# A change to a kernel

A Trainium2 kernel in raw Bass. Each change is traced through the code before it is run; then its result is given, and at the end why.

## The inputs

The reference program's inputs, by name, type and shape:

~~~text
x: float32 [8, 128, 256]
ctx_2048: float32 [8, 128, 256]
mask_Bx1x2048_fk1: float32 [8, 1, 256]
L0_attn_Wq: float32 [256, 2048]
L0_attn_Wk: float32 [256, 2048]
L0_attn_Wv: float32 [256, 4096]
L0_attn_Wo: float32 [4096, 256]
L0_attn_Wa: float32 [256, 16]
L0_attn_Wb: float32 [256, 16]
L0_attn_qcw: float32 [2048, 4]
L0_attn_qcb: float32 [2048]
L0_attn_kcw: float32 [2048, 4]
L0_attn_kcb: float32 [2048]
L0_attn_vcw: float32 [4096, 4]
L0_attn_vcb: float32 [4096]
L0_xattn_Wq: float32 [128, 128]
L0_xattn_bq: float32 [128]
L0_xattn_Wk: float32 [128, 128]
L0_xattn_bk: float32 [128]
L0_xattn_Wv: float32 [128, 128]
L0_xattn_bv: float32 [128]
L0_ffn_router_w: float32 [8, 256]
L0_ffn_shared_gate: float32 [176, 256]
L0_ffn_shared_up: float32 [176, 256]
L0_ffn_shared_down: float32 [256, 176]
L0_ffn_w_gate: float32 [8, 176, 256]
L0_ffn_w_up: float32 [8, 176, 256]
L0_ffn_w_down: float32 [8, 256, 176]
~~~

## The kernel

This version passes the check below. Parts that the changes do not touch are left out, as marked.

~~~python
from contextlib import ExitStack
import numpy as np
import concourse.bass as bass
from concourse import mybir
F32, F16, BF16 = mybir.dt.float32, mybir.dt.float16, mybir.dt.bfloat16
ACT = mybir.ActivationFunctionType
ALU = mybir.AluOpType
AX = mybir.AxisListType
P = 128
B, T, H = 8, 128, 256
CH = H // P
HK, DK, VE = 16, 128, 256
TAPS = 4
TILES = 2 + VE // P
G = 2
NB = B // G
TOK = NB * T
STEPS = HK * G
LOOPS = STEPS // 4 - 2
LEVELS = 7
XH, XD = 16, 8
NE, NI, NIH = 8, 176, 88
WSCALE = 64.0
NEG = -1e30
EPS = 1e-5
XBIG = 1e6 * XD ** 0.5 / WSCALE
# ... lines 27 to 56 left out
    def __init__(self, i, c):
        self.i, self.c = i, c
    def at(self, d):
        return Step(self.i, self.c + d)
    def valid(self):
        return self.i is not None or 0 <= self.c < STEPS
    def count(self, per, upto):
        return per * self.c + upto if self.i is None else self.i * (4 * per) + (per * self.c + upto)
    @property
    def head(self):
        return self.c // 2 if self.i is None else self.i * 2 + self.c // 2
    @property
    def group(self):
        return self.c % 2
def need(eng, sem, value):
    if isinstance(value, int) and value <= 0:
        return
    eng.wait_ge(sem, value)
def slots(eng, slot):
    for c in range(-2, 4):
        slot(Step(None, c))
    with eng.Fori(0, LOOPS) as i:
        for c in range(4, 8):
            slot(Step(i, c))
    for c in range(4 + 4 * LOOPS, STEPS + 1):
        slot(Step(None, c))
def build(nc, d, out):
    with ExitStack() as whole:
        def sem(name):
            return whole.enter_context(nc.semaphore(name))
        def sb(name, shape, dt, ctx=whole):
            return ctx.enter_context(nc.sbuf_tensor(name, shape, dt))
        bank = [whole.enter_context(nc.psum_tensor(f"bank{n}", [P, 512], F32)) for n in range(4)]
        quad = whole.enter_context(nc.psum_tensor("quad", [P, 4, 512], F32))
# ... lines 91 to 113 left out
        def lb(name, shape, dt):
            return sb(name, shape, dt, loop)
# ... lines 116 to 120 left out
        levels = lb("levels", [P, LEVELS, P], F16)
# ... lines 122 to 144 left out
        n2m = lb("n2m", [P, 2, NB], F32)
        lnn = lb("lnn", [P, 2, NB], F32)
# ... lines 147 to 149 left out
        rows = lb("rows", [P, P], BF16)
        decay = lb("decay", [P, NB, 2, T], F32)
        lm = lb("lm", [P, 4, NB, 2, T], F32)
        ct = lb("ct", [P, 4, LEVELS, NB, T], F16)
# ... lines 154 to 157 left out
        x0f = lb("x0f", [P, NB, T], F32)
        r16 = lb("r16", [P, NB, T], F16)
        y0s = lb("y0s", [P, NB, T], F16)
        pt = lb("pt", [P, NB, T], F32)
# ... lines 162 to 164 left out
        def xb_(name, shape, dt):
            return sb(name, shape, dt, xc)
# ... lines 167 to 188 left out
        def fb(name, shape, dt):
            return sb(name, shape, dt, ff)
# ... lines 191 to 219 left out
        gate_psum, gate_step, gate_act, cum_psum, gates_done = [sem(n) for n in ("gate_psum", "gate_step", "gate_act", "cum_psum", "gates_done")]
# ... lines 221 to 224 left out
        squared, norm_psum, norm_sb, norm_ln, rc_done, part_step, rows_psum, rows_sb = [sem(n) for n in (
            "squared", "norm_psum", "norm_sb", "norm_ln", "rc_done", "part_step", "rows_psum", "rows_sb")]
        exponent, decayed, kq_psum, lm_done, masked = [sem(n) for n in ("exponent", "decayed", "kq_psum", "lm_done", "masked")]
        t1b_psum, t1b_sb, uxb_psum, uxb_sb = [sem(n) for n in ("t1b_psum", "t1b_sb", "uxb_psum", "uxb_sb")]
        t1c_psum, t1c_sb, uxc_psum, uxc_sb = [sem(n) for n in ("t1c_psum", "t1c_sb", "uxc_psum", "uxc_sb")]
        x0_full, res_psum, res_sb, y0_psum, y0_sb, y_psum, y_sb, out_psum, added = [sem(n) for n in (
            "x0_full", "res_psum", "res_sb", "y0_psum", "y0_sb", "y_psum", "y_sb", "out_psum", "added")]
# ... lines 232 to 234 left out
         xq_stack, xk_stack, xv_done, xmax_psum, xmax, xsplit, xrow_psum, xq_full, xe_psum, xe_sb, xo_psum, xo_step, xt2_psum, v9_ones,
         ) = [sem(n) for n in (
             "xln_ready", "xq_psum", "xk_psum", "xv_psum", "xq_sb", "xk_sb", "xv_sb", "xq_masked", "xk_masked", "xq_high", "xk_high",
             "xq_tmp", "xk_tmp", "xq_stack", "xk_stack", "xv_done", "xmax_psum", "xmax", "xsplit", "xrow_psum", "xq_full", "xe_psum",
             "xe_sb", "xo_psum", "xo_step", "xt2_psum", "v9_ones")]
        (ft_psum, ft_sb, ftb_sb, lg_psum, lg_sb, lg_max, lg_exp, route, sh_psum, sh_sig, sh_h, eg_psum, eg_sig, eg_h, sd_psum, de_psum,
         acc_step) = [sem(n) for n in (
             "ft_psum", "ft_sb", "ftb_sb", "lg_psum", "lg_sb", "lg_max", "lg_exp", "route", "sh_psum", "sh_sig", "sh_h", "eg_psum",
             "eg_sig", "eg_h", "sd_psum", "de_psum", "acc_step")]
        ubank = [bank[0], bank[1]]
        ebank = [bank[2], bank[3]]
        bt, bx, ctk, cx = [quad[:, n, :] for n in range(4)]
        rowsp = ebank[0][:].bitcast(BF16)[:, 0:P]
        normp = ebank[1][:, 0:2 * NB]
        block = whole.enter_context(nc.Block())
        @block.sync
        def _(sp):
            for b in range(B):
                sp.dma_start(x1[:, b, :], x_in[:, b, :]).then_inc(x_loaded, 16)
            sp.dma_start(ident[:], d["ident"]).then_inc(consts_loaded, 16)
            sp.dma_start(tri[:], d["tri"]).then_inc(consts_loaded, 16)
            sp.dma_start(levels[:], d["levels"]).then_inc(consts_loaded, 16)
            sp.dma_start(wab[:, :, 0:HK], d["L0_attn_Wa"].rearrange("(c p) n -> p c n", p=P)).then_inc(consts_loaded, 16)
            sp.dma_start(wab[:, :, HK:], d["L0_attn_Wb"].rearrange("(c p) n -> p c n", p=P)).then_inc(consts_loaded, 16)
            sp.dma_start(cw[:], d["conv_w"]).then_inc(consts_loaded, 16)
# ... lines 260 to 268 left out
            def slot(k):
                a = k.at(2)
                if k.c % 2 == 0:
                    if k.i is None and k.c == -2:
                        load_w(0)
                        load_wo(0, 0)
                    nxt = k.at(4)
                    if nxt.valid():
                        need(sp, w_split, nxt.head)
                        load_w(nxt.head)
                        if nxt.c // 2 >= 2:
                            sp.wait_ge(z_psum, nxt.at(-4).count(2, 4))
                        load_wo(nxt.head, (nxt.c // 2) % 2)
            slots(sp, slot)
# ... lines 283 to 294 left out
        def _(pool):
# ... lines 296 to 302 left out
            g.memset(epsc[:], EPS).then_inc(eps_set, 1)
            pool.wait_ge(consts_loaded, 16 * 7)
            g.tensor_copy(ident16[:], ident[:]).then_inc(consts_cast, 1)
            g.tensor_copy(identb[:], ident[:]).then_inc(consts_cast, 1)
            g.tensor_scalar(ident64[:], ident[:], 64.0, None, ALU.mult).then_inc(consts_cast, 1)
            g.tensor_scalar(cw[:], cw[:], 1.0 / WSCALE, None, ALU.mult).then_inc(conv_scaled, 1)
            for dst, src in ((ctxs[:], d["ctx_2048"].rearrange("b p s -> p b s")), (wqs[:], d["xq"]), (wks[:], d["xk"]), (wvt[:], d["xv"]),
                             (bqs[:], d["xbq"]), (bks[:], d["xbk"]), (stackcol[:], d["stackcol"]),
# ... lines 311 to 316 left out
            def split(h, ring, user):
                if user is not None:
                    pool.wait_ge(proj, user.count(4, 8))
                    pool.wait_ge(tapped, user.count(12, 24))
                pool.wait_ge(w_loaded, h * 64 + 64)
                w = wraw[:].rearrange("p n c t -> p (n c t)")
                wh = whi[:, ring].rearrange("p n c t -> p (n c t)")
                g.tensor_tensor(w, w, c64[:].to_broadcast([P, TILES * CH * P]), ALU.mult).then_inc(w_high, 1)
                pool.wait_ge(w_high, h * 2 + 1)
                g.tensor_tensor(wh, w, zero[:].to_broadcast([P, TILES * CH * P]), ALU.add).then_inc(w_high, 1)
                g.tensor_copy(cwh[:, ring, :, 0:TAPS], cw[:, h]).then_inc(conv_set, 1)
                g.tensor_copy(cwh[:, ring, :, TAPS], cb[:, h]).then_inc(conv_set, 1)
                pool.wait_ge(w_high, h * 2 + 2)
                g.tensor_tensor(wlo[:, ring].rearrange("p n c t -> p (n c t)"), w, wh, ALU.subtract).then_inc(w_split, 1)
            pool.wait_ge(conv_scaled, 3)
            split(0, 0, None)
            def slot(k):
                b0 = k.at(1)
                if b0.valid():
                    r = b0.c % 2
                    pool.wait_ge(silu, b0.count(2, 1))
                    need(pool, norm_psum, b0.count(1, 0))
                    g.tensor_tensor(sq[:], kq[:, r], kq[:, r], ALU.mult).then_inc(squared, 1)
                    pool.wait_ge(rc_done, b0.count(2, 2))
                    need(pool, rows_psum, b0.count(1, 0))
                    g.tensor_tensor(parts[:, 0:12], rc[:], zero[:].to_broadcast([P, 12]), ALU.add).then_inc(part_step, 1)
                    pool.wait_ge(part_step, b0.count(4, 1))
                    g.tensor_tensor(rest[:], rc[:], parts[:, 0:12], ALU.subtract).then_inc(part_step, 1)
                    pool.wait_ge(part_step, b0.count(4, 2))
                    g.tensor_tensor(parts[:, 12:24], rest[:], zero[:].to_broadcast([P, 12]), ALU.add).then_inc(part_step, 1)
                    pool.wait_ge(part_step, b0.count(4, 3))
                    g.tensor_tensor(parts[:, 24:36], rest[:], parts[:, 12:24], ALU.subtract).then_inc(part_step, 1)
                if k.c % 2 == 0 and k.at(4).valid():
                    nxt = k.at(4)
                    first = k.i is None and k.c <= -2
                    split(nxt.head, (nxt.c // 2) % 2, None if first else nxt.at(-4))
                if b0.valid():
                    pool.wait_ge(lm_done, b0.count(2, 2))
                    need(pool, t1c_psum, b0.at(-4).count(6, 6))
                    for l in range(LEVELS):
                        g.tensor_tensor(ct[:, b0.c % 4, l], lm[:, b0.c % 4, :, 0, :],
                                        levels[:, l, :].unsqueeze(1).to_broadcast([P, NB, T]), ALU.mult).then_inc(masked, 1)
            slots(pool, slot)
            pool.wait_ge(added, STEPS * 2)
            g.memset(v9[:], 1.0).then_inc(v9_ones, 1)
            g.memset(mrow[:], 0.0).then_inc(v9_ones, 1)
            pool.wait_ge(xattn_loaded, 160)
            for b in range(B):
                mrowb = maskrow[:, b, :].unsqueeze(1).to_broadcast([P, 4, H])
                pool.wait_ge(xk_sb, 4 * b + 4)
                need(pool, xk_stack, b)
                g.tensor_tensor(km[:], kf[:], mrowb, ALU.mult).then_inc(xk_masked, 1)
                pool.wait_ge(xq_sb, 4 * b + 4)
                need(pool, xq_stack, b)
                g.tensor_tensor(qm[:], qf[:], mrowb, ALU.mult).then_inc(xq_masked, 1)
                pool.wait_ge(xk_high, b + 1)
                g.tensor_scalar(kt_[:], kh[:], stackcol[:, 2:3], stackcol[:, 4:5], ALU.mult, ALU.add).then_inc(xk_tmp, 1)
                pool.wait_ge(xq_high, b + 1)
                g.tensor_scalar(qt_[:], qh[:], stackcol[:, 0:1], None, ALU.mult).then_inc(xq_tmp, 1)
        def norm_act(act, n):
            act.wait_ge(aggr_done, B * (n + 1))
            if n == 0:
                act.wait_ge(eps_set, 1)
            nc.scalar.activation(lnv[:], mv[:, :, 1], ACT.Ln, bias=epsc[:, 0:1]).then_inc(lnvar_done, 1)
            act.wait_ge(lnvar_done, n + 1)
            nc.scalar.activation(rstd[:], lnv[:], ACT.Exp, scale=-0.5).then_inc(rstd_done, 1)
        @block.scalar
        def _(act):
            s = nc.scalar
            norm_act(act, 0)
            for b in range(B):
                act.wait_ge(xt_psum, b + 1)
                s.activation(xt[:, :, b * T:(b + 1) * T], bank[b % 2][:, 0:H].rearrange("p (c t) -> p c t", c=CH), ACT.Copy).then_inc(xt_full, 1)
                act.wait_ge(xt_full, b + 1)
                s.activation(xth[:, :, b * T:(b + 1) * T], xt[:, :, b * T:(b + 1) * T], ACT.Copy).then_inc(xt_high, 1)
            act.wait_ge(gate_step, 1)
            s.activation(ga[:], gz[:], ACT.Abs).then_inc(gate_act, 1)
            act.wait_ge(gate_act, 1)
            s.activation(ga[:], ga[:], ACT.Exp, scale=-1.0).then_inc(gate_act, 1)
            act.wait_ge(gate_act, 2)
            s.activation(ga[:], ga[:], ACT.Ln, bias=1.0).then_inc(gate_act, 1)
            def t1_copy(psum_sem, sb_sem, dst, src, st, upto):
                act.wait_ge(psum_sem, st.count(6, upto))
                s.activation(dst, src, ACT.Copy).then_inc(sb_sem, 1)
            def slot(k):
                a, b0, b, c = k.at(2), k.at(1), k, k.at(-1)
                def bcopy(level, hf):
                    if b.valid():
                        t1_copy(t1b_psum, t1b_sb, t1b[:, 2 * hf:2 * hf + 2], bt[:, 0:256].rearrange("p (j t) -> p j t", j=2), b, 2 * (level - 1) + hf + 1)
                def ccopy(level, hf):
                    if c.valid():
                        t1_copy(t1c_psum, t1c_sb, t1c[:, 2 * hf:2 * hf + 2], ctk[:, 0:256].rearrange("p (j t) -> p j t", j=2), c, 2 * (level - 4) + hf + 1)
                def zcopy(n):
                    if b.valid():
                        act.wait_ge(z_psum, b.count(2, n + 1))
                        need(act, out_psum, b.at(-2).count(2, 2))
                        s.activation(zz[:, b.c % 2, 2 * n:2 * n + 2], ubank[n][:].rearrange("p (j n) -> p j n", j=2), ACT.Copy).then_inc(z_sb, 1)
                def bias(n):
                    if a.valid():
                        act.wait_ge(proj, a.count(4, n + 1))
                        need(act, silu, a.count(2, 0 if n < 2 else 0))
                        if n == 0:
                            act.wait_ge(conv_set, a.head * 2 + 2)
                        s.activation(y[:, n], ubank[n % 2][:].rearrange("p (j t) -> p j t", j=NB), ACT.Identity,
                                     scale=cwh[:, (a.c // 2) % 2, n, TAPS - 1:TAPS],
                                     bias=cwh[:, (a.c // 2) % 2, n, TAPS:TAPS + 1]).then_inc(biased, 1)
                def exp(hf):
                    if b0.valid():
                        act.wait_ge(exponent, b0.count(2, hf + 1))
                        need(act, lm_done, b0.count(2, hf - 1))
                        s.activation(decay[:, 2 * hf:2 * hf + 2], ebank[hf][:].rearrange("p (j a t) -> p j a t", j=2, a=2), ACT.Exp).then_inc(decayed, 1)
                def x0copy(hf):
                    if c.valid():
                        js = slice(2 * hf, 2 * hf + 2)
                        act.wait_ge(uxc_sb, c.count(6, 5 + hf))
                        need(act, y0_psum, c.count(2, hf - 1))
                        s.activation(x0f[:, js], x0h[:, js], ACT.Copy).then_inc(x0_full, 1)
                def y0copy(hf):
                    if c.valid():
                        act.wait_ge(y0_psum, c.count(2, hf + 1))
                        s.activation(y0s[:, 2 * hf:2 * hf + 2], cx[:, 0:256].rearrange("p (j t) -> p j t", j=2), ACT.Copy, scale=1.0 / 64).then_inc(y0_sb, 1)
                def ycopy(hf):
                    if c.valid():
                        act.wait_ge(y_psum, c.count(2, hf + 1))
                        s.activation(pt[:, 2 * hf:2 * hf + 2], cx[:, 0:256].rearrange("p (j t) -> p j t", j=2), ACT.Copy).then_inc(y_sb, 1)
                ccopy(4, 0)
                zcopy(0)
                if b0.valid():
                    act.wait_ge(norm_sb, b0.count(1, 1))
                    s.activation(lnn[:], n2m[:], ACT.Ln).then_inc(norm_ln, 1)
                ccopy(4, 1)
                zcopy(1)
                bcopy(1, 0)
                ccopy(5, 0)
                bias(0)
                if b0.valid():
                    act.wait_ge(rows_psum, b0.count(1, 1))
                    s.activation(rows[:], rowsp, ACT.Copy).then_inc(rows_sb, 1)
                bcopy(1, 1)
                ccopy(5, 1)
                bcopy(2, 0)
                ccopy(6, 0)
                exp(0)
                bias(1)
                bcopy(2, 1)
                ccopy(6, 1)
                x0copy(0)
                exp(1)
                bcopy(3, 0)
                x0copy(1)
                bias(2)
                bcopy(3, 1)
                y0copy(0)
                bias(3)
                ycopy(0)
                y0copy(1)
                ycopy(1)
                if a.valid():
                    r = a.c % 2
                    act.wait_ge(tapped, a.count(12, 6))
                    need(act, kq_psum, a.at(-2).count(2, 2))
                    need(act, squared, a.count(1, -1))
                    s.activation(kq[:, r].rearrange("p j a t -> p a j t"), y[:, 0:2], ACT.Silu).then_inc(silu, 1)
                    act.wait_ge(tapped, a.count(12, 12))
                    need(act, z_psum, a.at(-2).count(2, 2))
                    s.activation(vt[:, r], y[:, 2:4].rearrange("p a j t -> p a (j t)"), ACT.Silu).then_inc(silu, 1)
            slots(act, slot)
            norm_act(act, 1)
            act.wait_ge(xattn_loaded, 160)
            def xproj(b):
                for gq in range(4):
                    act.wait_ge(xk_psum, 4 * b + gq + 1)
                    need(act, xk_masked, b)
                    s.activation(kf[:, gq], bank[gq % 2][:, 0:H], ACT.Identity, bias=bks[:, gq:gq + 1]).then_inc(xk_sb, 1)
                for gq in range(4):
                    act.wait_ge(xq_psum, 4 * b + gq + 1)
                    need(act, xq_masked, b)
                    s.activation(qf[:, gq], bank[gq % 2][:, 0:H], ACT.Identity, bias=bqs[:, gq:gq + 1]).then_inc(xq_sb, 1)
                act.wait_ge(xk_masked, b + 1)
                need(act, xk_tmp, b)
                s.activation(kh[:], km[:], ACT.Copy).then_inc(xk_high, 1)
                act.wait_ge(xq_masked, b + 1)
                need(act, xq_tmp, b)
                s.activation(qh[:], qm[:], ACT.Copy).then_inc(xq_high, 1)
            for b in range(B):
                xproj(b)
                for gq in range(4):
# ... lines 504 to 506 left out
                    s.activation(et[:, n % 2].rearrange("p r a t -> p (r a t)"), quad[:].rearrange("p r n -> p (r n)"), ACT.Exp,
                                 scale=XD ** -0.5).then_inc(xe_sb, 1)
            norm_act(act, 2)
            for b in range(B):
                act.wait_ge(ft_psum, b + 1)
                cols = slice(b * T, (b + 1) * T)
                s.activation(ft[:, :, cols], bank[b % 2][:, 0:H].rearrange("p (c t) -> p c t", c=CH), ACT.Copy).then_inc(ft_sb, 1)
                act.wait_ge(ft_sb, b + 1)
                s.activation(ftb[:, :, cols], ft[:, :, cols], ACT.Copy).then_inc(ftb_sb, 1)
            act.wait_ge(lg_max, 2)
            s.activation(expl[:], logit[:], ACT.Exp).then_inc(lg_exp, 1)
# ... lines 518 to 545 left out
        def _(dve):
# ... lines 547 to 562 left out
            def slot(k):
                a, b0, b, c = k.at(2), k.at(1), k, k.at(-1)
                def level_b(level, hf):
                    if not b.valid():
                        return
                    js = slice(2 * hf, 2 * hf + 2)
                    u = ux[:, b.c % 2, js].rearrange("p j a t -> p j (a t)")
                    dve.wait_ge(uxb_psum, b.count(8, 2 * level + hf + 1))
                    pr = bx[:].rearrange("p (j n) -> p j n", j=2)
                    if level == 0:
                        need(dve, uxc_psum, b.at(-2).count(6, 6))
                        idb = ident16[:].unsqueeze(1).to_broadcast([P, 4, P])
                        v.tensor_tensor(ux[:, b.c % 2, js].rearrange("p j a t -> p (j a) t"), idb, bx[:].rearrange("p (n t) -> p n t", n=4), ALU.subtract).then_inc(uxb_sb, 1)
                    else:
                        dve.wait_ge(uxb_sb, b.count(8, 2 * (level - 1) + hf + 1))
                        v.tensor_tensor(u, u, pr, ALU.subtract).then_inc(uxb_sb, 1)
                def level_c(level, hf):
                    if not c.valid():
                        return
                    js = slice(2 * hf, 2 * hf + 2)
                    n = 2 * (level - 4) + hf + 1
                    dve.wait_ge(uxc_psum, c.count(6, n))
                    if level == 4:
                        dve.wait_ge(uxb_sb, c.count(8, 7 + hf))
                    else:
                        dve.wait_ge(uxc_sb, c.count(6, n - 2))
                    if level < 6:
                        u = ux[:, c.c % 2, js].rearrange("p j a t -> p j (a t)")
                        v.tensor_tensor(u, u, cx[:].rearrange("p (j n) -> p j n", j=2), ALU.subtract).then_inc(uxc_sb, 1)
                    else:
                        need(dve, res_psum, c.at(-1).count(2, hf + 1))
                        v.tensor_tensor(x0h[:, js], ux[:, c.c % 2, js, 1], cx[:, 0:256].rearrange("p (j t) -> p j t", j=2), ALU.subtract).then_inc(uxc_sb, 1)
                def residual(hf):
                    if c.valid():
                        js = slice(2 * hf, 2 * hf + 2)
                        dve.wait_ge(res_psum, c.count(2, hf + 1))
                        need(dve, y_psum, c.at(-1).count(2, hf + 1))
                        v.scalar_tensor_tensor(out=r16[:, js], in0=ctk[:, 0:256].rearrange("p (j t) -> p j t", j=2), scalar=-64.0,
                                               in1=ident64[:].unsqueeze(1).to_broadcast([P, 2, P]), op0=ALU.mult, op1=ALU.add).then_inc(res_sb, 1)
                def taps(n):
                    if not a.valid():
                        return
                    u = ubank[n % 2][:].rearrange("p (j t) -> p j t", j=NB)
                    dve.wait_ge(biased, a.count(4, n + 1))
                    for sh in range(1, TAPS):
                        if sh > 1:
                            dve.wait_ge(tapped, a.count(12, 3 * n + sh - 1))
                        v.scalar_tensor_tensor(out=y[:, n, :, sh:], in0=u[:, :, 0:T - sh], scalar=cwh[:, (a.c // 2) % 2, n, TAPS - 1 - sh:TAPS - sh],
                                               in1=y[:, n, :, sh:], op0=ALU.mult, op1=ALU.add).then_inc(tapped, 1)
                def lmul(hf):
                    if b0.valid():
                        js = slice(2 * hf, 2 * hf + 2)
                        dve.wait_ge(kq_psum, b0.count(2, hf + 1))
                        dve.wait_ge(decayed, b0.count(2, hf + 1))
                        need(dve, y0_psum, b0.at(-4).count(2, 2))
                        need(dve, masked, b0.at(-4).count(7, 7))
                        v.tensor_tensor(lm[:, b0.c % 4, js].rearrange("p j a t -> p (j a t)"), ebank[hf][:], decay[:, js].rearrange("p j a t -> p (j a t)"), ALU.mult).then_inc(lm_done, 1)
                def add_out(hf):
                    if c.valid():
                        dve.wait_ge(out_psum, c.count(2, hf + 1))
                        bs = slice(4 * c.group + 2 * hf, 4 * c.group + 2 * hf + 2)
                        need(dve, added, c.at(-1).count(2, hf + 1))
                        v.tensor_tensor(x1[:, bs], x1[:, bs], ctk[:].rearrange("p (j n) -> p j n", j=2), ALU.add).then_inc(added, 1)
                if b0.valid():
                    dve.wait_ge(norm_psum, b0.count(1, 1))
                    need(dve, norm_ln, b0.count(1, 0))
                    v.tensor_scalar(n2m[:].rearrange("p a j -> p (a j)"), normp, 1e-24, None, ALU.max).then_inc(norm_sb, 1)
                level_b(0, 0)
                level_c(4, 0)
                level_b(0, 1)
                if b0.valid():
                    dve.wait_ge(norm_ln, b0.count(1, 1))
                    need(dve, part_step, b0.count(4, -2))
                    bs = slice(4 * b0.group, 4 * b0.group + 4)
                    if k.i is None and k.c == -1:
                        dve.wait_ge(gates_done, 2)
                    v.scalar_tensor_tensor(out=rc[:, 0:8].rearrange("p (a j) -> p a j", a=2), in0=lnn[:], scalar=-0.5,
                                           in1=gcum[:, b0.head, bs].unsqueeze(1).to_broadcast([P, 2, NB]), op0=ALU.mult, op1=ALU.add).then_inc(rc_done, 1)
                    v.scalar_tensor_tensor(out=rc[:, 8:12], in0=lnn[:, 0], scalar=-0.5, in1=gcol[:, b0.head, bs], op0=ALU.mult, op1=ALU.add).then_inc(rc_done, 1)
                level_c(4, 1)
                level_b(1, 0)
                level_c(5, 0)
                taps(0)
                level_b(1, 1)
                level_c(5, 1)
                level_b(2, 0)
                level_c(6, 0)
                taps(1)
                level_b(2, 1)
                level_c(6, 1)
                lmul(0)
                level_b(3, 0)
                residual(0)
                taps(2)
                lmul(1)
                level_b(3, 1)
                residual(1)
                taps(3)
                add_out(0)
                add_out(1)
            slots(dve, slot)
            norm_dve(dve, 1)
            dve.wait_ge(xattn_loaded, 160)
            dve.wait_ge(v9_ones, 2)
            for b in range(B):
                for st in range(2):
                    dve.wait_ge(xv_psum, 2 * b + st + 1)
                    need(dve, xv_done, 2 * b + st - 1)
                    v.tensor_tensor(vtmp[:, st], bank[2][:, 0:P], bvrow[:], ALU.add).then_inc(xv_sb, 1)
                    dve.wait_ge(xv_sb, 2 * b + st + 1)
                    need(dve, xo_psum, 4 * b)
                    v.tensor_scalar(v9[:, st, :, 0:XD], vtmp[:, st].rearrange("p (h d) -> p h d", h=XH), maskcol[:, b, st:st + 1], None, ALU.mult).then_inc(xv_done, 1)
                dve.wait_ge(xk_tmp, b + 1)
                need(dve, xe_psum, 4 * b)
                v.scalar_tensor_tensor(out=kst[:], in0=km[:], scalar=stackcol[:, 3:4], in1=kt_[:], op0=ALU.mult, op1=ALU.add).then_inc(xk_stack, 1)
                dve.wait_ge(xq_tmp, b + 1)
                need(dve, xmax_psum, 4 * b)
                need(dve, xq_full, b)
                v.scalar_tensor_tensor(out=qst[:], in0=qm[:], scalar=stackcol[:, 1:2], in1=qt_[:], op0=ALU.mult, op1=ALU.add).then_inc(xq_stack, 1)
                for gq in range(4):
                    dve.wait_ge(xmax_psum, 4 * b + gq + 1)
                    need(dve, xsplit, 3 * b)
                    v.tensor_reduce(mx[:, gq].rearrange("p r a -> p (r a)"), quad[:].rearrange("p r (a s) -> p (r a) s", a=2), AX.X, ALU.max).then_inc(xmax, 1)
                dve.wait_ge(xmax, 4 * b + 4)
                mr = mrow[:].rearrange("p a g r n -> p g r a n")
                v.tensor_scalar(mxs[:], mx[:], -1.0 / WSCALE, None, ALU.mult).then_inc(xsplit, 1)
                dve.wait_ge(xsplit, 3 * b + 1)
                need(dve, xrow_psum, b)
# ... lines 691 to 701 left out
                dve.wait_ge(xo_step, 3 * b + 1)
                v.tensor_tensor(rcm[:], rcp[:], maskcol[:, b, :].unsqueeze(2).to_broadcast([P, 2, XH]), ALU.mult).then_inc(xo_step, 1)
                dve.wait_ge(xo_step, 3 * b + 2)
                need(dve, xt2_psum, b)
# ... lines 706 to 771 left out
        def _(pe):
# ... lines 773 to 791 left out
            def slot(k):
                a, b0, b, c = k.at(2), k.at(1), k, k.at(-1)
                def proj_(n):
                    if not a.valid():
                        return
                    hr = (a.c // 2) % 2
                    cols = slice(a.group * TOK, (a.group + 1) * TOK)
                    if n == 0:
                        pe.wait_ge(w_split, a.head + 1)
                    if n < 2:
                        if b.valid():
                            pe.wait_ge(z_sb, b.count(2, n + 1))
                        else:
                            need(pe, tapped, a.count(12, 3 * n - 3))
                    else:
                        pe.wait_ge(tapped, a.count(12, 3 * n - 3))
                    ops = [(w_, x_, ch) for w_, x_ in ((whi, xth), (whi, xtl), (wlo, xth)) for ch in range(CH)]
                    for m, (w_, x_, ch) in enumerate(ops):
                        mm = t.matmul(ubank[n % 2][:], w_[:, hr, n, ch, :], x_[:, ch, cols], start=(m == 0), stop=(m == len(ops) - 1))
                    mm.then_inc(proj, 1)
                def z(n):
                    if not b.valid():
                        return
                    r, hr = b.c % 2, (b.c // 2) % 2
                    pe.wait_ge(tapped, a.count(12, 3 * n - 3) if a.valid() else STEPS * 12)
                    if n == 0:
                        pe.wait_ge(silu, b.count(2, 2))
                        pe.wait_ge(wo_loaded[hr], 16 * (b.c // 4 + 1) if b.i is None else b.i * 16 + 16 * (b.c // 4 + 1))
                    for j in range(2):
                        for vc in range(2):
                            mm = t.matmul(ubank[n][:, j * H:(j + 1) * H], vt[:, r, vc, (2 * n + j) * T:(2 * n + j + 1) * T], wo[:, hr, vc, :], start=(vc == 0), stop=(vc == 1))
                    mm.then_inc(z_psum, 1)
                def norms():
                    if not b0.valid():
                        return
                    pe.wait_ge(squared, b0.count(1, 1))
                    need(pe, lm_done, b0.count(2, 0))
                    for kind in range(2):
                        for j in range(NB):
                            mm = t.matmul(normp[:, kind * NB + j:kind * NB + j + 1], sq[:, j, kind, :], ones[:], start=True, stop=True)
                    mm.then_inc(norm_psum, 1)
                def turn():
                    if not b0.valid():
                        return
                    pe.wait_ge(part_step, b0.count(4, 4))
                    t.transpose(rowsp, parts[:], identb[:]).then_inc(rows_psum, 1)
                def exponents(hf):
                    if not b0.valid():
                        return
                    pe.wait_ge(rows_sb, b0.count(1, 1))
                    if hf == 1:
                        pe.wait_ge(norm_sb, b0.count(1, 1))
                    e = ebank[hf]
                    t.matmul(e[:], identb[:], causal[:].rearrange("p n t -> p (n t)"), start=True, stop=False, skip_group_check=True)
                    for jj in range(2):
                        j = 2 * hf + jj
                        t.matmul(e[:, jj * 256:(jj + 1) * 256], rows[:], select[:, 8 + j, :].unsqueeze(1).to_broadcast([P, 2, P]), start=False, stop=False, skip_group_check=True)
                        for kind in range(2):
                            o = jj * 256 + kind * P
                            mm = t.matmul(e[:, o:o + P], select[:, kind * NB + j, :], rows[:], start=False, stop=True, skip_group_check=True)
                    mm.then_inc(exponent, 1)
                def grams(hf):
                    if not b0.valid():
                        return
                    r = b0.c % 2
                    pe.wait_ge(decayed, b0.count(2, hf + 1))
                    for jj in range(2):
                        j = 2 * hf + jj
                        mm = t.matmul(ebank[hf][:, jj * 256:(jj + 1) * 256], kq[:, r, j, 0, :], kq[:, r, j].rearrange("p a t -> p (a t)"), start=True, stop=True)
                    mm.then_inc(kq_psum, 1)
                def b_first(hf):
                    if not b.valid():
                        return
                    pe.wait_ge(masked, b.count(7, 1))
                    need(pe, uxb_sb, b.count(8, hf))
                    for jj in range(2):
                        cj = ct[:, b.c % 4, 0, 2 * hf + jj]
                        t.matmul(bx[:, jj * 256:jj * 256 + P], ident16[:], cj, start=True, stop=True)
                        mm = t.matmul(bx[:, jj * 256 + P:jj * 256 + 256], cj, ident16[:], start=True, stop=True)
                    mm.then_inc(uxb_psum, 1)
                def t1(st, level, hf, dst, psum_sem, sb_sem, n, x_sem, x_n, per):
                    pe.wait_ge(x_sem, x_n)
                    pe.wait_ge(masked, st.count(7, level + 1))
                    need(pe, sb_sem, st.count(6, n - 1))
                    for jj in range(2):
                        mm = t.matmul(dst[:, jj * P:(jj + 1) * P], ct[:, st.c % 4, level, 2 * hf + jj], ux[:, st.c % 2, 2 * hf + jj, 1], start=True, stop=True)
                    mm.then_inc(psum_sem, 1)
                def both(st, hf, dst, t1s, sb_sem, n, x_sem, x_n, psum_sem):
                    pe.wait_ge(sb_sem, st.count(6, n))
                    need(pe, x_sem, x_n)
                    for jj in range(2):
                        j = 2 * hf + jj
                        t.matmul(dst[:, jj * 256:jj * 256 + P], t1s[:, j], ux[:, st.c % 2, j, 0], start=True, stop=True)
                        mm = t.matmul(dst[:, jj * 256 + P:jj * 256 + 256], ux[:, st.c % 2, j, 0], t1s[:, j], start=True, stop=True)
                    mm.then_inc(psum_sem, 1)
                def b_t1(level, hf):
                    if b.valid():
                        t1(b, level, hf, bt, t1b_psum, t1b_sb, 2 * (level - 1) + hf + 1, uxb_sb, b.count(8, 2 * (level - 1) + hf + 1), 8)
                def b_ux(level, hf):
                    if b.valid():
                        both(b, hf, bx, t1b, t1b_sb, 2 * (level - 1) + hf + 1, uxb_sb, b.count(8, 2 * level + hf), uxb_psum)
                def c_t1(level, hf):
                    if c.valid():
                        n = 2 * (level - 4) + hf + 1
                        if level == 4:
                            if hf == 0:
                                need(pe, added, c.count(2, 0))
                            t1(c, level, hf, ctk, t1c_psum, t1c_sb, n, uxb_sb, c.count(8, 7 + hf), 8)
                        else:
                            t1(c, level, hf, ctk, t1c_psum, t1c_sb, n, uxc_sb, c.count(6, n - 2), 6)
                def c_ux(level, hf):
                    if not c.valid():
                        return
                    n = 2 * (level - 4) + hf + 1
                    if level == 4 and hf == 0:
                        need(pe, y_sb, c.count(2, 0))
                    if level < 6:
                        both(c, hf, cx, t1c, t1c_sb, n, uxc_sb, c.count(6, n - 1), uxc_psum)
                    else:
                        pe.wait_ge(t1c_sb, c.count(6, n))
                        pe.wait_ge(uxc_sb, c.count(6, n - 1))
                        for jj in range(2):
                            j = 2 * hf + jj
                            mm = t.matmul(cx[:, jj * P:(jj + 1) * P], ux[:, c.c % 2, j, 0], t1c[:, j], start=True, stop=True)
                        mm.then_inc(uxc_psum, 1)
                def residual(hf):
                    if not c.valid():
                        return
                    pe.wait_ge(x0_full, c.count(2, hf + 1))
                    pe.wait_ge(uxc_sb, c.count(6, 5 + hf))
                    if hf == 0:
                        pe.wait_ge(t1c_sb, c.count(6, 6))
                    else:
                        pe.wait_ge(res_sb, c.count(2, 1))
                    for jj in range(2):
                        j = 2 * hf + jj
                        o = ctk[:, jj * P:(jj + 1) * P]
                        t.matmul(o, lm[:, c.c % 4, j, 0], x0f[:, j], start=True, stop=False)
                        mm = t.matmul(o, ident16[:], x0h[:, j], start=False, stop=True)
                    mm.then_inc(res_psum, 1)
                def y0(hf):
                    if not c.valid():
                        return
                    pe.wait_ge(uxc_sb, c.count(6, 6))
                    if hf == 1:
                        pe.wait_ge(y_sb, c.count(2, 1))
                    for jj in range(2):
                        j = 2 * hf + jj
                        mm = t.matmul(cx[:, jj * P:(jj + 1) * P], x0f[:, j], lm[:, c.c % 4, j, 1], start=(jj == 0), stop=False, skip_group_check=True)
                    mm.then_inc(y0_psum, 1)
                def y1(hf):
                    if not c.valid():
                        return
                    pe.wait_ge(res_sb, c.count(2, hf + 1))
                    pe.wait_ge(y0_sb, c.count(2, hf + 1))
                    for jj in range(2):
                        j = 2 * hf + jj
                        mm = t.matmul(cx[:, jj * P:(jj + 1) * P], r16[:, j], y0s[:, j], start=False, stop=True, skip_group_check=True)
                    mm.then_inc(y_psum, 1)
                def outp(hf):
                    if not c.valid():
                        return
                    pe.wait_ge(y_sb, c.count(2, hf + 1))
                    pe.wait_ge(z_sb, c.count(2, hf + 1))
                    if hf == 0:
                        pe.wait_ge(res_sb, c.count(2, 2))
                    else:
                        pe.wait_ge(added, c.count(2, 1))
                    for jj in range(2):
                        j = 2 * hf + jj
                        mm = t.matmul(ctk[:, jj * H:(jj + 1) * H], pt[:, j], zz[:, c.c % 2, j], start=True, stop=True)
                    mm.then_inc(out_psum, 1)
                norms()
                b_first(0)
                c_t1(4, 0)
                z(0)
                b_first(1)
                c_ux(4, 0)
                c_t1(4, 1)
                z(1)
                b_t1(1, 0)
                c_ux(4, 1)
                c_t1(5, 0)
                proj_(0)
                turn()
                b_ux(1, 0)
                b_t1(1, 1)
                c_ux(5, 0)
                c_t1(5, 1)
                exponents(0)
                b_ux(1, 1)
                b_t1(2, 0)
                c_ux(5, 1)
                c_t1(6, 0)
                exponents(1)
                proj_(1)
                b_ux(2, 0)
                b_t1(2, 1)
                c_ux(6, 0)
                c_t1(6, 1)
                grams(0)
                b_ux(2, 1)
                b_t1(3, 0)
                c_ux(6, 1)
                proj_(2)
                b_ux(3, 0)
                b_t1(3, 1)
                residual(0)
                grams(1)
                b_ux(3, 1)
                residual(1)
                y0(0)
                proj_(3)
                y1(0)
                outp(0)
                y0(1)
                y1(1)
                outp(1)
            slots(pe, slot)
            pe.wait_ge(xattn_loaded, 160)
            pe.wait_ge(z_sb, STEPS * 2)
            pe.wait_ge(lm_done, STEPS * 2)
            pe.wait_ge(tapped, STEPS * 12)
            pe.wait_ge(added, STEPS * 2)
            pe.wait_ge(y_sb, STEPS * 2)
            pe.wait_ge(uxb_sb, STEPS * 8)
            for b in range(B):
                pe.wait_ge(xn_done, B + b + 1)
                for gq in range(4):
                    if gq >= 2:
                        pe.wait_ge(xk_sb, 4 * b + gq - 1)
                    else:
                        need(pe, xq_sb, 4 * b + gq - 1)
                    t.matmul(bank[gq % 2][:, 0:H], wks[:, gq], ctxs[:, b], start=True, stop=True).then_inc(xk_psum, 1)
                for gq in range(4):
                    if gq >= 2:
                        pe.wait_ge(xq_sb, 4 * b + gq - 1)
                    else:
                        pe.wait_ge(xk_sb, 4 * b + gq + 3)
                    t.matmul(bank[gq % 2][:, 0:H], wqs[:, gq], xn[:, b], start=True, stop=True).then_inc(xq_psum, 1)
                for st in range(2):
                    if st == 0:
                        need(pe, xo_step, 3 * b)
                    else:
                        pe.wait_ge(xv_sb, 2 * b + 1)
                    t.matmul(bank[2][:, 0:P], ctxs[:, b, st * P:(st + 1) * P], wvt[:], start=True, stop=True).then_inc(xv_psum, 1)
                pe.wait_ge(xk_stack, b + 1)
                pe.wait_ge(xq_stack, b + 1)
# ... lines 1040 to 1147 left out
def kernel(**inputs):
# ... lines 1149 to 1154 left out
    def heads(v, n):
        return v.reshape(HK, n, P, -1).transpose(2, 0, 1, 3)
# ... lines 1157 to 1186 left out
    for n, v in host.items():
        v = np.ascontiguousarray(v)
        arrays["in_" + n] = v
        d[n] = nc.dram_tensor("in_" + n, v.shape, mybir.dt.from_np(v.dtype), kind="ExternalInput").ap()
    out = nc.dram_tensor("out_0", (B, T, H), F32, kind="ExternalOutput").ap()
# ... lines 1192 to 1195 left out
~~~

## The check

Each version is built for the chip and then run in the instruction-level simulator with its race detector on. The run must end, and the outputs must be finite and agree with the reference within bounds. A version can fail by a data race, a semaphore race, a deadlock, NaN or inf, wrong values, a read of memory that it has not written, or a refusal by the build. The simulator fills memory that was never written with NaN and refuses most reads of bytes that still belong to an earlier tile.

## Change 1, to the kernel above

~~~diff
--- before.py
+++ after.py
@@ -244,6 +244,7 @@
         ubank = [bank[0], bank[1]]
         ebank = [bank[2], bank[3]]
         bt, bx, ctk, cx = [quad[:, n, :] for n in range(4)]
+        ybank = [cx, bt]
         rowsp = ebank[0][:].bitcast(BF16)[:, 0:P]
         normp = ebank[1][:, 0:2 * NB]
         block = whole.enter_context(nc.Block())
@@ -331,12 +332,23 @@
             pool.wait_ge(conv_scaled, 3)
             split(0, 0, None)
             def slot(k):
-                b0 = k.at(1)
+                b, b0 = k, k.at(1)
+                def cut(levels_):
+                    if not b.valid():
+                        return
+                    pool.wait_ge(lm_done, b.count(2, 2))
+                    need(pool, t1c_psum, b.at(-4).count(6, 6))
+                    for l in levels_:
+                        g.tensor_tensor(ct[:, b.c % 4, l], lm[:, b.c % 4, :, 0, :],
+                                        levels[:, l, :].unsqueeze(1).to_broadcast([P, NB, T]), ALU.mult).then_inc(masked, 1)
+                cut(range(0, 2))
                 if b0.valid():
                     r = b0.c % 2
                     pool.wait_ge(silu, b0.count(2, 1))
                     need(pool, norm_psum, b0.count(1, 0))
                     g.tensor_tensor(sq[:], kq[:, r], kq[:, r], ALU.mult).then_inc(squared, 1)
+                cut(range(2, 4))
+                if b0.valid():
                     pool.wait_ge(rc_done, b0.count(2, 2))
                     need(pool, rows_psum, b0.count(1, 0))
                     g.tensor_tensor(parts[:, 0:12], rc[:], zero[:].to_broadcast([P, 12]), ALU.add).then_inc(part_step, 1)
@@ -346,16 +358,11 @@
                     g.tensor_tensor(parts[:, 12:24], rest[:], zero[:].to_broadcast([P, 12]), ALU.add).then_inc(part_step, 1)
                     pool.wait_ge(part_step, b0.count(4, 3))
                     g.tensor_tensor(parts[:, 24:36], rest[:], parts[:, 12:24], ALU.subtract).then_inc(part_step, 1)
+                cut(range(4, LEVELS))
                 if k.c % 2 == 0 and k.at(4).valid():
                     nxt = k.at(4)
                     first = k.i is None and k.c <= -2
                     split(nxt.head, (nxt.c // 2) % 2, None if first else nxt.at(-4))
-                if b0.valid():
-                    pool.wait_ge(lm_done, b0.count(2, 2))
-                    need(pool, t1c_psum, b0.at(-4).count(6, 6))
-                    for l in range(LEVELS):
-                        g.tensor_tensor(ct[:, b0.c % 4, l], lm[:, b0.c % 4, :, 0, :],
-                                        levels[:, l, :].unsqueeze(1).to_broadcast([P, NB, T]), ALU.mult).then_inc(masked, 1)
             slots(pool, slot)
             pool.wait_ge(added, STEPS * 2)
             g.memset(v9[:], 1.0).then_inc(v9_ones, 1)
@@ -434,42 +441,46 @@
                 def y0copy(hf):
                     if c.valid():
                         act.wait_ge(y0_psum, c.count(2, hf + 1))
-                        s.activation(y0s[:, 2 * hf:2 * hf + 2], cx[:, 0:256].rearrange("p (j t) -> p j t", j=2), ACT.Copy, scale=1.0 / 64).then_inc(y0_sb, 1)
+                        s.activation(y0s[:, 2 * hf:2 * hf + 2], ybank[hf][:, 0:256].rearrange("p (j t) -> p j t", j=2), ACT.Copy, scale=1.0 / 64).then_inc(y0_sb, 1)
                 def ycopy(hf):
                     if c.valid():
                         act.wait_ge(y_psum, c.count(2, hf + 1))
-                        s.activation(pt[:, 2 * hf:2 * hf + 2], cx[:, 0:256].rearrange("p (j t) -> p j t", j=2), ACT.Copy).then_inc(y_sb, 1)
+                        s.activation(pt[:, 2 * hf:2 * hf + 2], ybank[hf][:, 0:256].rearrange("p (j t) -> p j t", j=2), ACT.Copy).then_inc(y_sb, 1)
+                def logs():
+                    if b0.valid():
+                        act.wait_ge(norm_sb, b0.count(1, 1))
+                        s.activation(lnn[:], n2m[:], ACT.Ln).then_inc(norm_ln, 1)
+                def rowcopy():
+                    if b0.valid():
+                        act.wait_ge(rows_psum, b0.count(1, 1))
+                        s.activation(rows[:], rowsp, ACT.Copy).then_inc(rows_sb, 1)
+                zcopy(0)
                 ccopy(4, 0)
-                zcopy(0)
-                if b0.valid():
-                    act.wait_ge(norm_sb, b0.count(1, 1))
-                    s.activation(lnn[:], n2m[:], ACT.Ln).then_inc(norm_ln, 1)
+                zcopy(1)
                 ccopy(4, 1)
-                zcopy(1)
                 bcopy(1, 0)
+                bias(0)
                 ccopy(5, 0)
-                bias(0)
-                if b0.valid():
-                    act.wait_ge(rows_psum, b0.count(1, 1))
-                    s.activation(rows[:], rowsp, ACT.Copy).then_inc(rows_sb, 1)
                 bcopy(1, 1)
+                logs()
                 ccopy(5, 1)
                 bcopy(2, 0)
+                bias(1)
                 ccopy(6, 0)
-                exp(0)
-                bias(1)
+                rowcopy()
                 bcopy(2, 1)
                 ccopy(6, 1)
+                exp(0)
+                bcopy(3, 0)
                 x0copy(0)
+                bias(2)
                 exp(1)
-                bcopy(3, 0)
+                bcopy(3, 1)
                 x0copy(1)
-                bias(2)
-                bcopy(3, 1)
                 y0copy(0)
+                y0copy(1)
                 bias(3)
                 ycopy(0)
-                y0copy(1)
                 ycopy(1)
                 if a.valid():
                     r = a.c % 2
@@ -623,41 +634,44 @@
                         bs = slice(4 * c.group + 2 * hf, 4 * c.group + 2 * hf + 2)
                         need(dve, added, c.at(-1).count(2, hf + 1))
                         v.tensor_tensor(x1[:, bs], x1[:, bs], ctk[:].rearrange("p (j n) -> p j n", j=2), ALU.add).then_inc(added, 1)
-                if b0.valid():
-                    dve.wait_ge(norm_psum, b0.count(1, 1))
-                    need(dve, norm_ln, b0.count(1, 0))
-                    v.tensor_scalar(n2m[:].rearrange("p a j -> p (a j)"), normp, 1e-24, None, ALU.max).then_inc(norm_sb, 1)
-                level_b(0, 0)
-                level_c(4, 0)
-                level_b(0, 1)
-                if b0.valid():
+                def floor():
+                    if b0.valid():
+                        dve.wait_ge(norm_psum, b0.count(1, 1))
+                        need(dve, norm_ln, b0.count(1, 0))
+                        v.tensor_scalar(n2m[:].rearrange("p a j -> p (a j)"), normp, 1e-24, None, ALU.max).then_inc(norm_sb, 1)
+                def terms():
+                    if not b0.valid():
+                        return
                     dve.wait_ge(norm_ln, b0.count(1, 1))
                     need(dve, part_step, b0.count(4, -2))
                     bs = slice(4 * b0.group, 4 * b0.group + 4)
-                    if k.i is None and k.c == -1:
-                        dve.wait_ge(gates_done, 2)
                     v.scalar_tensor_tensor(out=rc[:, 0:8].rearrange("p (a j) -> p a j", a=2), in0=lnn[:], scalar=-0.5,
                                            in1=gcum[:, b0.head, bs].unsqueeze(1).to_broadcast([P, 2, NB]), op0=ALU.mult, op1=ALU.add).then_inc(rc_done, 1)
                     v.scalar_tensor_tensor(out=rc[:, 8:12], in0=lnn[:, 0], scalar=-0.5, in1=gcol[:, b0.head, bs], op0=ALU.mult, op1=ALU.add).then_inc(rc_done, 1)
+                level_c(4, 0)
+                level_b(0, 0)
+                level_b(0, 1)
                 level_c(4, 1)
                 level_b(1, 0)
+                taps(0)
                 level_c(5, 0)
-                taps(0)
                 level_b(1, 1)
+                floor()
                 level_c(5, 1)
                 level_b(2, 0)
+                terms()
+                taps(1)
                 level_c(6, 0)
-                taps(1)
                 level_b(2, 1)
                 level_c(6, 1)
+                level_b(3, 0)
+                taps(2)
+                residual(0)
+                level_b(3, 1)
                 lmul(0)
-                level_b(3, 0)
-                residual(0)
-                taps(2)
-                lmul(1)
-                level_b(3, 1)
                 residual(1)
                 taps(3)
+                lmul(1)
                 add_out(0)
                 add_out(1)
             slots(dve, slot)
@@ -886,6 +900,8 @@
                     mm.then_inc(psum_sem, 1)
                 def b_t1(level, hf):
                     if b.valid():
+                        if level == 1 and hf == 0:
+                            need(pe, y_sb, b.count(2, -2))
                         t1(b, level, hf, bt, t1b_psum, t1b_sb, 2 * (level - 1) + hf + 1, uxb_sb, b.count(8, 2 * (level - 1) + hf + 1), 8)
                 def b_ux(level, hf):
                     if b.valid():
@@ -933,11 +949,11 @@
                     if not c.valid():
                         return
                     pe.wait_ge(uxc_sb, c.count(6, 6))
-                    if hf == 1:
-                        pe.wait_ge(y_sb, c.count(2, 1))
+                    if hf == 1 and b.valid():
+                        pe.wait_ge(t1b_sb, b.count(6, 6))
                     for jj in range(2):
                         j = 2 * hf + jj
-                        mm = t.matmul(cx[:, jj * P:(jj + 1) * P], x0f[:, j], lm[:, c.c % 4, j, 1], start=(jj == 0), stop=False, skip_group_check=True)
+                        mm = t.matmul(ybank[hf][:, jj * P:(jj + 1) * P], x0f[:, j], lm[:, c.c % 4, j, 1], start=(jj == 0), stop=False, skip_group_check=True)
                     mm.then_inc(y0_psum, 1)
                 def y1(hf):
                     if not c.valid():
@@ -946,7 +962,7 @@
                     pe.wait_ge(y0_sb, c.count(2, hf + 1))
                     for jj in range(2):
                         j = 2 * hf + jj
-                        mm = t.matmul(cx[:, jj * P:(jj + 1) * P], r16[:, j], y0s[:, j], start=False, stop=True, skip_group_check=True)
+                        mm = t.matmul(ybank[hf][:, jj * P:(jj + 1) * P], r16[:, j], y0s[:, j], start=False, stop=True, skip_group_check=True)
                     mm.then_inc(y_psum, 1)
                 def outp(hf):
                     if not c.valid():
@@ -961,51 +977,51 @@
                         j = 2 * hf + jj
                         mm = t.matmul(ctk[:, jj * H:(jj + 1) * H], pt[:, j], zz[:, c.c % 2, j], start=True, stop=True)
                     mm.then_inc(out_psum, 1)
-                norms()
+                z(0)
+                c_t1(4, 0)
                 b_first(0)
-                c_t1(4, 0)
-                z(0)
-                b_first(1)
+                z(1)
                 c_ux(4, 0)
                 c_t1(4, 1)
-                z(1)
+                b_first(1)
                 b_t1(1, 0)
+                proj_(0)
                 c_ux(4, 1)
                 c_t1(5, 0)
-                proj_(0)
-                turn()
                 b_ux(1, 0)
                 b_t1(1, 1)
+                norms()
                 c_ux(5, 0)
                 c_t1(5, 1)
-                exponents(0)
                 b_ux(1, 1)
                 b_t1(2, 0)
+                proj_(1)
                 c_ux(5, 1)
                 c_t1(6, 0)
-                exponents(1)
-                proj_(1)
+                turn()
                 b_ux(2, 0)
                 b_t1(2, 1)
                 c_ux(6, 0)
                 c_t1(6, 1)
-                grams(0)
+                exponents(0)
                 b_ux(2, 1)
                 b_t1(3, 0)
                 c_ux(6, 1)
                 proj_(2)
+                exponents(1)
                 b_ux(3, 0)
                 b_t1(3, 1)
                 residual(0)
-                grams(1)
+                grams(0)
                 b_ux(3, 1)
                 residual(1)
                 y0(0)
+                y0(1)
                 proj_(3)
                 y1(0)
+                grams(1)
+                y1(1)
                 outp(0)
-                y0(1)
-                y1(1)
                 outp(1)
             slots(pe, slot)
             pe.wait_ge(xattn_loaded, 160)
~~~

### Trace

1. Hunks in order.
- `ybank = [cx, bt]`: half 1 of y moves to quad bank 0.
- Pool: `ct` masking becomes `cut` on step `b = k` instead of `b0`, split 2/2/3 around `sq` and `parts`; semaphores `lm_done`, `t1c_psum`, `masked`.
- Act: `y0copy` and `ycopy` read `ybank[hf]`; `logs` and `rowcopy` named; slot reordered.
- DVE: `floor` and `terms` named; slot reordered; the block `if k.i is None and k.c == -1: dve.wait_ge(gates_done, 2)` is removed.
- PE: `b_t1(1,0)` gains a `y_sb` wait; `y0(1)` waits on `t1b_sb` instead of `y_sb`; `y0` and `y1` write `ybank[hf]`; slot reordered.

2. Removed wait. `terms` reads `gcum[:, b0.head, bs]` and `gcol[:, b0.head, bs]`, first at slot k = -1 (b0 = 0). The deleted wait on `gates_done` stood directly before these two reads and is the only printed use of that semaphore. Does another printed wait cover them? `terms` keeps `norm_ln >= 1` and `need(part_step, -2)`, the latter skipped. `norm_ln` comes from act `logs`, through `norm_sb`, `norm_psum`, `squared`, `silu`, `tapped`, `biased`, `proj`. Act's own prologue ends with the `Ln` on `ga` that raises `gate_act` to 3; it writes `ga`, not `gcum` or `gcol`. No printed link in this chain waits on `gates_done`.

3. Who writes `gcum` and `gcol`? The act prologue and the pool slot code are printed and do not; the PE writes only PSUM. The writers fall in left-out lines (DVE prologue 547 to 562 among them), so they are not printed. The printed wait for a count of 2, placed on DVE and only at the first slot, pairs two completions with these two operands. If the producers share the DVE queue, program order is not enough: the Trainium skill, "VectorE: DVE Perf Modes", states that the drain does not make a same-engine read-after-write safe and that the compiler treats it as needing a semaphore. The same page notes that one intervening op removed the stale read in measurement, so values may be right. The edge is gone at k = -1, on every schedule.

4. Deadlock, first slots. k = -2 (a = 0): `proj_(0)`, `bias(0)`, `taps(0)` chain; `proj_(2)` waits `tapped >= 3`, met by `taps(0)`; the silus close the slot. k = -1: pool `sq` needs `silu >= 1`; PE `norms` needs `squared >= 1`; then `floor`, `logs`, `terms`, pool `parts`, `turn`, `rowcopy`, `exponents(0)`, `exp(0)`, `grams(0)`, `lmul(0)`. On act the order is `bias(0)`, `logs`, `bias(1)`, `rowcopy`, `exp(0)`, `bias(2)`, `exp(1)`; on PE `proj_(0)`, `norms`, `proj_(1)`, `turn`, `exponents(0)`, `proj_(2)`, `exponents(1)`. DVE runs `taps(0)`, `floor`, `terms`, `taps(1)`. Each wait points backwards; `terms` is reached.

5. Deadlock, middle slot k = 5 (a = 7, b0 = 6, b = 5, c = 4).
- `cut` needs `lm_done >= 12`, raised by `lmul(1)` in slot 4, and `t1c_psum >= 12` (step 1, slot 2).
- `b_first(0)` needs `masked >= 36`, the first `cut`. `b_t1(1,0)` needs 37; `b_t1(2,0)` needs 38, from `cut(2,4)` behind `sq`, which waits `silu >= 13` from slot 4.
- `cut(4,7)` follows `parts`; its levels are read by `c_t1` in slot 6.
- `z(0)` waits `tapped >= 7*12 - 3 = 81`, `z(1)` 84, both from slot 4.
- `b_first(1)` needs `uxb_sb >= 41` from `level_b(0,0)`, behind `level_c(4,0)`, which needs `c_ux(4,0)`; PE issues that earlier.
- `terms` sits behind `level_b(2,0)`? The order is `level_c(5,1)`, `level_b(2,0)`, `terms`. `level_b(2,0)` needs `b_ux(2,0)`, and PE issues `turn()` before `b_ux(2,0)`. `turn` waits `part_step >= b0.count(4,4) = 28`. Pool raises that only after `rc_done >= b0.count(2,2) = 14`, raised by `terms`.

6. That closes a loop; test it at the first slot where it exists. `level_b` needs `b.valid()`, so k = 0 (b = 0, b0 = 1). DVE: `level_b(2,0)` does `dve.wait_ge(uxb_psum, b.count(8, 2*2+0+1))`, that is 5. PE increments `uxb_psum` in `b_first(0)`, `b_first(1)`, `b_ux(1,0)`, `b_ux(1,1)`: value 4 before `turn`. The fifth comes from `b_ux(2,0)`, after `turn()`. `turn` waits `part_step >= 8`; slot -1 left 4. Pool waits `rc_done >= 4`; slot -1 left 2, and the next two come from `terms`, behind `level_b(2,0)` on DVE. The cycle is: DVE `level_b(2,0)`, PE `b_ux(2,0)`, PE `turn`, pool `parts`, DVE `terms`, back to `level_b(2,0)`. No other instruction raises these semaphores. Checked against the diff: DVE lists `level_b(2, 0)`, `+terms()`, `+taps(1)`; PE lists `c_t1(6, 0)`, `+turn()`, `b_ux(2, 0)`. The hang at k = 0 is certain.

7. `bt` shared by t1 and y half 1. `y0(1)` waits `t1b_sb >= b.count(6,6)`, the last `bcopy(3,1)`. The next `b_t1(1,0)` at slot k waits `y_sb >= 2k - 2`, the `ycopy(1)` of step k - 2 in slot k - 1. At k = 32 `b` is invalid; the last `bcopy` was ordered in slot 31, and `c_ux(4,0)` waits `y_sb >= 62`. The group keeps `start=(jj == 0)` on its own bank, and no `b_t1` falls between `y0(1)` and `y1(1)`. This part holds.

8. `ebank`. `norms` writes bank 3 after `lm_done >= b0.count(2,0)`, which also orders `turn` into bank 2. `exponents(1)` keeps its `norm_sb` wait; `grams` follows `decayed`. `rows` is rewritten after `turn`, behind the previous `exponents` on PE. No new conflict appears here. Operands are unchanged in engine, dtype and size.

9. Which comes first? The reads of `gcum` and `gcol` in `terms` execute at k = -1, where `level_b` is skipped and step 4 shows the path open. The hang of step 6 arrives one slot later, at k = 0. The race rests on the removal of the only printed wait on `gates_done`, but its writers are unprinted, so a covering edge cannot be excluded, and it remains possible rather than proven. The hang is built from printed waits and counts alone and holds on every schedule.

10. Weighing. The version cannot finish. The cycle through `turn`, `part_step`, `rc_done`, `terms` and `uxb_psum >= 5` is certain and ranks first. The missing `gates_done` edge is possible and, if reported, would surface slightly earlier as a data race. The forecast is a deadlock at slot k = 0.

Verdict before the run: it deadlocks (chance of passing: 2 in 100).

### Result

The version deadlocked.

~~~text
DeadlockException: Deadlock detected!
simulate(): machine quiescent with 9 timeline(s) still parked — deadlock:
  Core 0: PE waits for PL, PL waits for DVE, DVE waits for PE.
  The program has branches, so an instruction said to be still to come may never run.
  Core 0: PE is stuck at I-4952 (Matmult, kernel.py:851): part_step (Sem139) is 4 and must be >= 8. PL I-251 (TensorTensor, kernel.py:354) would add 1, but comes 1 instruction after I-250, where PL is stuck; 43 more instructions would add to it.
  Core 0: PL is stuck at I-250 (EventSemaphore, just before kernel.py:354): rc_done (Sem138) is 2 and must be >= 4. DVE I-2486 (TensorScalarPtr, kernel.py:648) would add 1, but comes 3 instructions after I-2482, where DVE is stuck; 21 more instructions would add to it.
  Core 0: DVE is stuck at I-2482 (EventSemaphore, just before kernel.py:589): uxb_psum (Sem149) is 4 and must be >= 5. PE I-4958 (Matmult, kernel.py:899) would add 1, but comes 5 instructions after I-4952, where PE is stuck; 91 more instructions would add to it.
  Core 0: SP is stuck at I-84 (DMACopy, kernel.py:269): z_psum (Sem164) is 2 and must be >= 4. PE I-5035 (Matmult, kernel.py:836) would add 1, but comes 65 instructions after I-4952, where PE is stuck; 21 more instructions would add to it.
  Core 0: ACT is stuck at I-874 (Activation, kernel.py:456): rows_psum (Sem140) is 1 
~~~

## Trying a fix

Step 6 found this loop. PE in `turn` needs `part_step` 8 and sees 4; PL needs `rc_done` 4 and sees 2; DVE in `level_b(2, 0)` needs `uxb_psum` 5 and sees 4. `terms()` must precede `level_b(2, 0)`. The printed message is cut inside ACT's line.

~~~diff
--- before.py
+++ after.py
@@ -659,6 +659,6 @@
                 floor()
                 level_c(5, 1)
+                terms()
                 level_b(2, 0)
-                terms()
                 taps(1)
                 level_c(6, 0)
~~~

`terms()` then needs only `norm_ln` from `logs()`, behind `floor()` and `bcopy(1, 1)`, whose producers PE issues before `turn()`. So `parts` and `turn()` can finish and `b_ux(2, 0)` follows. A recount of the middle slot finds no second loop. The main risk is the removed `gates_done` wait: the run passed `terms()` at k = -1 without a report, and later `tapped` waits likely cover writers on DVE, but those lines are left out. Chance of passing: 86 in 100.

The patched version passed the check.

The run confirms the swap cures the cycle; it was not run on a chip. No order is added beyond the swap, which gives up issuing `level_b(2, 0)` ahead of the `norm_ln` wait.

Corrections: "must precede" is too strong, since by reading moving `turn()` behind `b_ux(2, 0)` cuts the cycle too. "needs only `norm_ln`" omits `need(dve, part_step, b0.count(4, -2))`, already met. The `gates_done` cover is a guess at left-out lines.

## Why change 1 failed

The rule comes from the code: a wait cannot be met by an increment that stands behind it in a chain of in-order queues. Before the change, the `rc_done` block stood between `level_b(0, 1)` and `level_c(4, 1)`, so DVE had needed only `uxb_psum >= 2` at k = 0, which the two `b_first` calls supply ahead of `turn()`. A chip would hang too: the counts cannot be reached on any schedule.

The trace in hindsight. Step 6 decided it, and its counts hold.

False steps:
- Step 3, "The edge is gone at k = -1, on every schedule": this is stated as certain although the writers are not printed, and the runs do not bear it out. The failing run executed `terms()` at k = -1 and ended in the deadlock, not in a race report.

Steps 2, 3 and 9 rested on left-out writers of `gcum` and `gcol`. The patched version does not restore the `gates_done` wait either, and the detector reported no race. The writers are not printed, and that pass settles nothing for the chip.

To carry over. When a change reorders the calls in a multi-engine slot, follow each moved wait to the instruction that supplies its count and check what stands ahead of that instruction on its own queue. Do this at the first slot where all pipeline stages involved are valid.
